# A change to a kernel

A Trainium2 kernel in Tile for eight cores. Each change is traced through the code before it is run; then its result is given, and at the end why.

## The inputs

From the reference program:

~~~python
kernel_name = 'mk_adaln_attn_ffn_d1_seqx_r8_fb44ea'
~~~

The reference program's inputs, by name, type and shape, before any split over the cores:

~~~text
x: bfloat16 [64, 32, 512]
cond_128: bfloat16 [64, 128]
fside_S_0: bfloat16 [32]
L0_cond_W0: bfloat16 [128, 128]
L0_cond_b0: bfloat16 [128]
L0_cond_W1: bfloat16 [128, 128]
L0_cond_b1: bfloat16 [128]
L0_cond_W2: bfloat16 [128, 8]
L0_cond_b2: bfloat16 [8]
L0_cond_weight: bfloat16 [8, 32, 32, 1]
L0_cond_bias_k: bfloat16 [8, 32]
L0_attn_Wq: bfloat16 [512, 512]
L0_attn_Wkv: bfloat16 [512, 32]
L0_attn_Wo: bfloat16 [512, 512]
L0_cond2_weight: bfloat16 [32, 8, 9]
L0_cond2_c_weight: bfloat16 [32, 128]
L0_ffn_W_org: bfloat16 [512, 512]
L0_ffn_lora_down: bfloat16 [8, 512, 64]
L0_ffn_lora_up: bfloat16 [8, 64, 512]
L0_ffn_lora_keys: bfloat16 [8, 128]
L0_ffn_Wq: bfloat16 [128, 512]
~~~

## The kernel

This version passes the check below.

~~~python
import ml_dtypes
import numpy as np
import concourse.bass as bass
from concourse import mybir
from concourse.libnrt import PhysicalAddress, logical_to_physical_core_id
from concourse.replica_groups import get_dma_mask_from_physical
BF = mybir.dt.bfloat16
FP = mybir.dt.float32
HF = mybir.dt.float16
ACTF = mybir.ActivationFunctionType
ALU = mybir.AluOpType
AX = mybir.AxisListType
ET = mybir.EngineType
def input_shard_spec():
    return {
        "x": (("core_a", "core_b", "hbm"), None, None),
        "cond_128": (("core_a", "core_b", "hbm"), None),
    }
def _const_tables():
    p = np.arange(128)
    a = np.zeros((128, 270), np.float32)
    a[:, 0:128] = np.eye(128)
    a[:, 128:132] = (p[:, None] // 32) == np.arange(4)[None, :]
    a[:, 132:136] = 0.25 * (((p[:, None] // 16) % 4) == np.arange(4)[None, :])
    a[:, 136:140] = ((p[:, None] % 32) // 8) == np.arange(4)[None, :]
    a[:, 140:142] = ((p[:, None] // 32) % 2) == np.arange(2)[None, :]
    a[:, 142:270] = (p[:, None] % 32) == (p[None, :] % 32)
    sel = np.zeros((8, 256), np.float32)
    for t in range(2):
        sel[:, 128 * t:128 + 128 * t] = np.arange(8)[:, None] == (4 * t + p[None, :] // 32)
    slopes = np.array([(2.0 ** (-0.25)) ** (i + 1) for i in range(32)], np.float32)
    q = np.arange(32)
    rel = (q[None, :] - q[:, None]).astype(np.float32)
    bias = slopes[None, :, None] * rel[:, None, :]
    bias = np.where((q[None, :] <= q[:, None])[:, None, :], bias, -1e30)
    hi = bias.astype(ml_dtypes.bfloat16)
    lo = np.where(bias > -1e29, bias - hi.astype(np.float32), 0.0)
    b = np.zeros((128, 512), np.float32)
    for j in range(2):
        hs = [8 * n + 4 * j + i for n in (0, 2, 1, 3) for i in range(4)]
        b[64 * j:64 * j + 32] = hi.astype(np.float32)[:, hs].reshape(32, 512)
        b[64 * j + 32:64 * j + 64] = lo[:, hs].reshape(32, 512)
    def split3(z):
        r = []
        for _ in range(3):
            w = z.astype(ml_dtypes.bfloat16).astype(np.float32)
            r.append(w)
            z = z - w
        return np.stack(r)
    c = np.zeros((70, 1152), np.float32)
    for gq in range(8):
        h = 8 * (0, 2, 1, 3)[gq % 4] + 4 * (gq // 4) + p // 32
        k = p % 32
        sl = slice(128 * gq, 128 * gq + 128)
        c[0:16, sl] = np.arange(16)[:, None] == (4 * (gq % 4) + p // 32)[None, :]
        c[32:64, sl] = q[:, None] == k[None, :]
        c[64:67, sl] = split3((slopes[h] * k).astype(np.float32))
        c[67:70, sl] = split3(-slopes[h])
    c[32:64, 1024:] = np.where(q[:, None] > (p % 32)[None, :], -1e30, 0.0)
    c[64:67, 1024:] = 1.0
    c[67:70, 1024:] = (p % 32)[None, :]
    return tuple(z.astype(ml_dtypes.bfloat16) for z in (a, b, sel, c))
def kernel(tc, ins, outs):
    nc = tc.nc
    v, s, g, t_, y_ = nc.vector, nc.scalar, nc.gpsimd, nc.tensor, nc.sync
    out = outs[0]
    ta, tb, ts, tl = _const_tables()
    ca_d = nc.inline_tensor(ta, name="const_a")
    cs_d = nc.inline_tensor(ts, name="const_s")
    cb_d = nc.inline_tensor(tb, name="const_b")
    cl_d = nc.inline_tensor(tl, name="const_l")
    with (
        tc.tile_pool(name="sb", bufs=1) as sb,
        tc.tile_pool(name="psum", bufs=1, space=bass.MemoryType.PSUM) as pp,
    ):
        def sbt(name, shape, dt=BF):
            return sb.tile(shape, dt, name=name, tag=name)
        def ps(t, shape=(128, 512), dt=FP):
            return pp.tile(list(shape), dt, name=f"w{t}", tag=f"w{t}", bufs=2)
        def ps2(t):
            return pp.tile([128, 1024], FP, name=f"S{t}", tag=f"S{t}", bufs=1)
        def bc(ap, dim, n):
            a = ap.unsqueeze(dim)
            sh = list(a.shape)
            sh[dim] = n
            return a.broadcast_to(sh)
        recv = [sbt("recv0", [128, 8, 512])] + [sbt(f"recv1{k}", [128, 8, 256]) for k in range(2)]
        osb = [sbt("osb0", [128, 512])] + [sbt(f"osb1{k}", [128, 256]) for k in range(2)]
        condT, cond = sbt("condT", [128, 8]), sbt("cond", [8, 128])
        W0, W1b, W2b = sbt("W0", [128, 128]), sbt("W1b", [128, 128]), sbt("W2b", [128, 8])
        W2 = sbt("W2", [128, 8], FP)
        b0, b1, b2 = sbt("b0", [1, 128]), sbt("b1", [1, 128]), sbt("b2", [1, 8])
        ca, cb, csel = sbt("ca", [128, 270]), sbt("cb", [128, 512]), sbt("csel", [8, 256])
        cl = sbt("cl", [70, 1152])
        p32, p32c = sbt("p32", [32, 8, 33]), sbt("p32c", [32, 201])
        x = [sbt(f"x{t}", [128, 512]) for t in range(2)]
        Wq, Wkv, Wo = sbt("Wq", [128, 4, 512]), sbt("Wkv", [128, 4, 32]), sbt("Wo", [128, 4, 512])
        Worg, down, up = sbt("Worg", [128, 4, 512]), sbt("down", [128, 8, 4, 64]), sbt("up", [128, 4, 512])
        Wqf, keys = sbt("Wqf", [128, 512]), sbt("keys", [8, 128])
        ones = sbt("ones", [128, 128])
        xp = [sbt(f"xp{t}", [128, 520]) for t in range(2)]
        ysr = [sbt(f"ysr{t}", [128, 4, 4, 32]) for t in range(2)]
        xr = ins["x"].rearrange("(t b) s h -> t (b s) h", t=2)
        dum = sbt("dum", [128, 1], FP)
        v.memset(dum[:], 0.0)
        v.memset(ones[:], 1.0)
        s.activation(dum[:], dum[:], ACTF.Gelu)
        y_.dma_start(out=condT[:], in_=ins["cond_128"].rearrange("b d -> d b"))
        y_.dma_start(out=W0[:], in_=ins["L0_cond_W0"][:, :])
        y_.dma_start(out=b0[:], in_=ins["L0_cond_b0"][:].unsqueeze(0))
        y_.dma_start(out=W1b[:], in_=ins["L0_cond_W1"][:, :])
        y_.dma_start(out=b1[:], in_=ins["L0_cond_b1"][:].unsqueeze(0))
        y_.dma_start(out=p32[:, :, 0:32], in_=ins["L0_cond_weight"].rearrange("k o i one -> o k (i one)"))
        y_.dma_start(out=ca[:], in_=ca_d[:, :])
        y_.dma_start(out=x[0][:], in_=xr[0])
        y_.dma_start(out=Wkv[:], in_=ins["L0_attn_Wkv"].rearrange("(c p) n -> p c n", p=128))
        y_.dma_start(out=x[1][:], in_=xr[1])
        y_.dma_start(out=cb[:], in_=cb_d[:, :])
        y_.dma_start(out=Wq[:], in_=ins["L0_attn_Wq"].rearrange("(c p) n -> p c n", p=128))
        y_.dma_start(out=cl[:], in_=cl_d[:, :])
        wor = ins["L0_attn_Wo"].rearrange("(n m e) o -> n e m o", n=2, m=4)
        for n in range(2):
            y_.dma_start(out=Wo[64 * n:64 * n + 64], in_=wor[n])
        y_.dma_start(out=Worg[:], in_=ins["L0_ffn_W_org"].rearrange("(c p) n -> p c n", p=128))
        y_.dma_start(out=down[:].rearrange("p e c r -> p e (c r)"),
                     in_=ins["L0_ffn_lora_down"].rearrange("e (p c) r -> p e (c r)", c=4))
        y_.dma_start(out=Wqf[:], in_=ins["L0_ffn_Wq"][:, :])
        y_.dma_start(out=up[:], in_=ins["L0_ffn_lora_up"].rearrange("(ch e) r o -> (e r) ch o", e=2))
        g.dma_start(out=W2b[:], in_=ins["L0_cond_W2"][:, :])
        g.dma_start(out=p32[:, :, 32], in_=ins["L0_cond_bias_k"].rearrange("k o -> o k"))
        g.dma_start(out=b2[:], in_=ins["L0_cond_b2"][:].unsqueeze(0))
        g.dma_start(out=csel[:], in_=cs_d[:, :])
        g.dma_start(out=p32c[:, 0:72], in_=ins["L0_cond2_weight"].rearrange("o i t -> o (i t)"))
        g.dma_start(out=p32c[:, 72:200], in_=ins["L0_cond2_c_weight"][:, :])
        g.dma_start(out=p32c[:, 200:201], in_=ins["fside_S_0"][:].unsqueeze(1))
        g.dma_start(out=cond[:], in_=ins["cond_128"][:, :])
        ident = ca[:, 0:128]
        m4, m8, mg, m2 = ca[:, 128:132], ca[:, 132:136], ca[:, 136:140], ca[:, 140:142]
        ind = ca[:, 142:270]
        with (
            tc.collective(replica_groups=[list(range(8))], shared_outs=[r[:] for r in recv], sems=3) as cc,
            tc.manual_schedule(engines={ET.PE, ET.Activation, ET.DVE, ET.Pool}),
        ):
            warm = ps2(1)
            def spin(n):
                for _ in range(n):
                    t_.matmul(warm[:, 0:128], lhsT=ones[:], rhs=ones[:], start=True, stop=True)
            spin(20)
            p1 = ps(0)
            t_.matmul(p1[:, 0:8], lhsT=W0[:], rhs=condT[:], start=True, stop=False)
            t_.matmul(p1[:, 0:8], lhsT=b0[:], rhs=ones[0:1, 0:8], start=False, stop=True)
            h1, h1h, h1l = sbt("h1", [128, 8], FP), sbt("h1h", [128, 8]), sbt("h1l", [128, 8])
            s.activation(h1h[:], p1[:, 0:8], ACTF.Gelu)
            s.activation(h1[:], p1[:, 0:8], ACTF.Gelu)
            v.tensor_tensor(h1l[:], h1[:], h1h[:], ALU.subtract)
            spin(5)
            p2 = ps(1)
            t_.matmul(p2[:, 0:8], lhsT=b1[:], rhs=ones[0:1, 0:8], start=True, stop=False)
            t_.matmul(p2[:, 0:8], lhsT=W1b[:], rhs=h1h[:], start=False, stop=False)
            t_.matmul(p2[:, 0:8], lhsT=W1b[:], rhs=h1l[:], start=False, stop=True)
            h2 = sbt("h2", [128, 8], FP)
            s.activation(h2[:], p2[:, 0:8], ACTF.Gelu)
            s.activation(dum[:], p2[:, 0:1], ACTF.Exp, scale=0.0)
            v.tensor_copy(W2[:], W2b[:])
            spin(3)
            p3 = ps(0)
            t_.matmul(p3[0:8, 0:8], lhsT=h2[:], rhs=W2[:], start=True, stop=False)
            t_.matmul(p3[0:8, 0:8], lhsT=ones[0:1, 0:8], rhs=b2[:], start=False, stop=True)
            prep = ps(1)
            t_.matmul(prep[:, 0:264], lhsT=ind[0:32], rhs=p32[:].rearrange("p k i -> p (k i)"), start=True, stop=True)
            spin(5)
            lm = sbt("lm", [8, 1], FP)
            v.tensor_reduce(lm[:], p3[0:8, 0:8], AX.X, ALU.max, negate=True)
            att16, ls, lr16 = sbt("att16", [8, 8], HF), sbt("ls", [8, 1], FP), sbt("lr16", [8, 1], HF)
            s.activation(att16[:], p3[0:8, 0:8], ACTF.Exp, bias=lm[:], accum_out=ls[:])
            prm = sbt("prm", [128, 8, 33])
            v.tensor_copy(prm[:].rearrange("p k i -> p (k i)"), prep[:, 0:264])
            with nc.allow_low_precision("softmax denominators in fp16, like the weights they scale"):
                v.reciprocal(lr16[:], ls[:])
            patt = ps(0)
            for t in range(2):
                t_.matmul(patt[:, 8 * t:8 * t + 8], lhsT=csel[:, 128 * t:128 * t + 128], rhs=att16[:],
                          start=True, stop=True)
            for t in range(2):
                t_.matmul(patt[:, 16 + t:17 + t], lhsT=csel[:, 128 * t:128 * t + 128], rhs=lr16[:],
                          start=True, stop=True)
            spin(14)
            aggT, dagb = [], []
            attc = sbt("attc", [128, 18], FP)
            lrs = attc[:, 16:18]
            m4r = sbt("m4r", [128, 2, 4], FP)
            for t in range(2):
                tmp = sbt(f"aggtmp{t}", [128, 8, 33], FP)
                if t == 0:
                    v.tensor_tensor(tmp[:], prm[:], bc(patt[:, 0:8], 2, 33), ALU.mult)
                    v.tensor_copy(attc[:], patt[:, 0:18])
                else:
                    g.tensor_tensor(tmp[:], prm[:], bc(attc[:, 8:16], 2, 33), ALU.mult)
                agg = sbt(f"agg{t}", [128, 33], FP)
                v.tensor_reduce(agg[:], tmp[:].rearrange("p k i -> p i k"), AX.X, ALU.add)
                if t == 0:
                    v.tensor_tensor(m4r[:], bc(m4, 1, 2), bc(lrs, 2, 4), ALU.mult)
                agt = sbt(f"agt{t}", [128, 32], FP)
                v.transpose(agt[:], agg[:, 0:32])
                ags = sbt(f"ags{t}", [128, 1], FP)
                v.tensor_tensor(ags[:], agg[:, 32:33], lrs[:, t:t + 1], ALU.mult)
                ab = sbt(f"aggT{t}", [128, 4, 32], HF)
                v.tensor_tensor(ab[:], bc(agt[:], 1, 4), bc(m4r[:, t, :], 2, 32), ALU.mult)
                aggT.append(ab)
                db = sbt(f"dagb{t}", [128, 128], HF)
                s.activation(db[:], ident, ACTF.Copy, scale=ags[:])
                dagb.append(db)
            WkR = sbt("WkR", [128, 4, 128])
            for c in range(4):
                g.tensor_copy(WkR[:, c, :].rearrange("p (h d) -> p h d", h=8), bc(Wkv[:, c, 0:16], 1, 8))
            Rm = [[sbt(f"Rm{t}{j}", [70, 128]) for j in range(2)] for t in range(2)]
            Vb = [sbt(f"Vb{t}", [128, 4, 68]) for t in range(2)]
            for t in range(2):
                g.tensor_copy(Vb[t][:, :, 64:68], bc(m4, 1, 4))
                g.memset(xp[t][:, 0:4], 0.0)
                g.memset(xp[t][:, 516:520], 0.0)
            g.dma_start(out=keys[:], in_=ins["L0_ffn_lora_keys"][:, :])
            for t in range(2):
                g.memset(ysr[t][:], 0.0)
            for t in range(2):
                for j in range(2):
                    g.tensor_copy(Rm[t][j][:], cl[:, 1024:1152])
            S = [None, None]
            st = [dict(), dict()]
            def stage_sb(t):
                sp = ps2(t)
                for hf in range(2):
                    t_.matmul(sp[:, hf * 512:(hf + 1) * 512], lhsT=ind[64 * hf:64 * hf + 64],
                              rhs=cb[64 * hf:64 * hf + 64], start=True, stop=True, skip_group_check=True)
                S[t] = sp
            def stage_a(t):
                pcT = ps(t)
                for c in range(4):
                    cs_ = slice(c * 128, (c + 1) * 128)
                    t_.matmul(pcT[:, cs_], lhsT=x[t][:, cs_], rhs=aggT[t][:].rearrange("p b o -> p (b o)"),
                              start=(c == 0), stop=True, skip_group_check=True)
                t_.matmul(pcT[:].rearrange("p (c n) -> p c n", c=4), lhsT=ones[:], rhs=bc(dagb[t][:], 1, 4),
                          start=False, stop=True, skip_group_check=True)
                cT = sbt(f"cT{t}", [128, 4, 128], HF)
                s.copy(cT[:, 0:2].rearrange("p c n -> p (c n)"), pcT[:, 0:256])
                if t == 0:
                    s.copy(cT[:, 2:4].rearrange("p c n -> p (c n)"), pcT[:, 256:512])
                else:
                    v.tensor_copy(cT[:, 2:4].rearrange("p c n -> p (c n)"), pcT[:, 256:512])
                st[t]["cT"] = cT
            def stage_kv(t):
                cT = st[t]["cT"]
                pkv = ps(t)
                for c in range(4):
                    t_.matmul(pkv[:, 0:128], lhsT=WkR[:, c, :], rhs=cT[:, c, :],
                              start=(c == 0), stop=(c == 3))
                for c in range(4):
                    t_.matmul(pkv[:, 128:144], lhsT=cT[:, c, :], rhs=Wkv[:, c, 16:32], start=(c == 0), stop=(c == 3))
                Kb = sbt(f"Kb{t}", [128, 4, 4, 32], HF)
                v.tensor_tensor(Kb[:], bc(pkv[:, 0:128].rearrange("p (b k) -> p b k", b=4), 2, 4),
                                bc(bc(m8, 1, 4), 3, 32), ALU.mult)
                Ve = sbt(f"Ve{t}", [128, 4, 16], HF)
                Vp = sbt(f"Vp{t}", [128, 16], HF)
                s.copy(Vp[:], pkv[:, 128:144])
                g.tensor_tensor(Ve[:], bc(Vp[:], 1, 4), bc(m4, 2, 16), ALU.mult)
                st[t].update(Ve=Ve, Kb=Kb)
            def stage_q(t, j):
                cT = st[t]["cT"]
                if j == 0:
                    st[t].update(pq=ps(t), qT=sbt(f"qT{t}", [128, 4, 128], HF))
                pq, qT = st[t]["pq"], st[t]["qT"]
                for i in (2 * j, 2 * j + 1):
                    n = (0, 2, 1, 3)[i]
                    for c in range(4):
                        t_.matmul(pq[:, i * 128:(i + 1) * 128], lhsT=Wq[:, c, n * 128:(n + 1) * 128],
                                  rhs=cT[:, c, :], start=(c == 0), stop=(c == 3))
                s.copy(qT[:, 2 * j:2 * j + 2].rearrange("p c n -> p (c n)"), pq[:, 256 * j:256 * j + 256])
            def stage_v(t):
                pv = ps(t)
                t_.matmul(pv[:, 0:64], lhsT=ind, rhs=st[t]["Ve"][:].rearrange("p b d -> p (b d)"), start=True, stop=True)
                Vr = sbt(f"Vr{t}", [128, 4, 16], HF)
                s.copy(Vr[:].rearrange("p b d -> p (b d)"), pv[:, 0:64])
                g.tensor_tensor(Vb[t][:, :, 0:64].rearrange("p b (h d) -> p b h d", h=4), bc(Vr[:], 2, 4),
                                bc(bc(m4, 1, 4), 3, 16), ALU.mult)
            def stage_s(t):
                qT, Kb = st[t]["qT"], st[t]["Kb"]
                for n in range(4):
                    for hf in range(2):
                        for b in range(4):
                            o = hf * 512 + n * 128
                            t_.matmul(S[t][32 * b:32 * b + 32, o:o + 128],
                                      lhsT=qT[64 * hf:64 * hf + 64, n, 32 * b:32 * b + 32],
                                      rhs=Kb[64 * hf:64 * hf + 64, b].rearrange("p h k -> p (h k)"),
                                      start=False, stop=True, skip_group_check=True)
            def stage_stq(t):
                qT, Kb = st[t]["qT"], st[t]["Kb"]
                ST = [ps(t), ps(t)]
                for b in range(4):
                    for j in range(2):
                        t_.matmul(ST[j][:].rearrange("p (n q) -> p n q", n=4)[:, :, 32 * b:32 * b + 32],
                                  lhsT=Kb[64 * j:64 * j + 64, b].rearrange("p h k -> p (h k)"),
                                  rhs=qT[64 * j:64 * j + 64, :, 32 * b:32 * b + 32],
                                  start=(b == 0), stop=True, skip_group_check=True)
                st[t]["ST"] = ST
                st[t]["AT"] = [sbt(f"AT{t}{j}", [128, 4, 128]) for j in range(2)]
            def stage_max(t, j):
                mx = sbt(f"mx{t}{j}", [128, 16])
                s3 = S[t][:].rearrange("p (h k) -> p h k", h=32)
                with nc.allow_low_precision("row max rounded to bf16"):
                    v.tensor_reduce(mx[:], s3[:, 16 * j:16 * j + 16], AX.X, ALU.max, negate=True)
                st[t][f"mx{j}"] = mx
            def stage_mt(t, j):
                mx = st[t][f"mx{j}"]
                pm = S[t][:, 512 * j:512 * j + 64].bitcast(BF)
                t_.transpose(pm[0:16, 0:128], mx[:], ident)
                s.copy(Rm[t][j][0:16, :], pm[0:16, 0:128])
            def stage_ep(t, j):
                ST = st[t]["ST"][j]
                for k in range(4):
                    gq = 4 * j + k
                    t_.matmul(ST[:, 128 * k:128 * k + 128], lhsT=cl[:, 128 * gq:128 * gq + 128], rhs=Rm[t][j][:],
                              start=False, stop=True, skip_group_check=True)
            def stage_ea(t, j):
                s.activation(st[t]["AT"][j][:].rearrange("p g n -> p (g n)"), st[t]["ST"][j][:], ACTF.Exp)
            def stage_av(t, j):
                AT = st[t]["AT"][j]
                if j == 0:
                    st[t]["pO"] = ps2(t)
                    st[t]["oT"] = sbt(f"oT{t}", [128, 4, 128])
                pO = st[t]["pO"]
                for k in range(4):
                    for b in range(4):
                        t_.matmul(pO[32 * b:32 * b + 32, 512 * j + 68 * k:512 * j + 68 * k + 68],
                                  lhsT=AT[:, k, 32 * b:32 * b + 32], rhs=Vb[t][:, b, :],
                                  start=True, stop=True, skip_group_check=True)
            def stage_n(t, j):
                po = st[t]["pO"][:, 512 * j:512 * j + 272].rearrange("p (g n) -> p g n", g=4)
                rD = sbt(f"rD{t}{j}", [128, 4, 4], FP)
                v.reciprocal(rD[:], po[:, :, 64:68])
                on = sbt(f"on{t}{j}", [128, 256])
                v.tensor_tensor(on[:].rearrange("p (g h d) -> p g h d", g=4, h=4),
                                po[:, :, 0:64].rearrange("p g (h d) -> p g h d", h=4), bc(rD[:], 3, 16), ALU.mult)
                st[t][f"on{j}"] = on
            def stage_ot(t, j):
                on, oT = st[t][f"on{j}"], st[t]["oT"]
                pt = ps(t, (128, 1024), BF)
                for k in range(2):
                    t_.transpose(pt[:, 128 * k:128 * k + 128], on[:, 128 * k:128 * k + 128], ident)
                s.copy(oT[:, j::2], pt[:, 0:256].rearrange("p (c n) -> p c n", c=2))
            def stage_o(t):
                oT = st[t]["oT"]
                px = ps(t)
                for c in (0, 2, 1, 3):
                    t_.matmul(px[:], lhsT=oT[:, c, :], rhs=Wo[:, c, :], start=(c == 0), stop=(c == 3))
                v.tensor_tensor(xp[t][:, 4:516], px[:], x[t][:], ALU.add)
            def stage_conv(t):
                yT = sbt(f"yT{t}", [128, 4, 128])
                py = ps2(t)
                for c in range(4):
                    for tt in range(-1, 9):
                        for r in range(2):
                            rs = slice(64 * r, 64 * r + 64)
                            o = py[:, 512 * r + 66 * c:512 * r + 66 * c + 66]
                            if tt < 0:
                                t_.matmul(o, lhsT=ones[rs, :], rhs=dctx[t][rs, :], start=True, stop=False)
                            else:
                                t_.matmul(o, lhsT=xp[t][rs, c + tt:c + tt + 509:4], rhs=Wc[rs, tt, :],
                                          start=False, stop=(tt == 8))
                for r in range(2):
                    pv = py[:, 512 * r:512 * r + 264].rearrange("p (c n) -> p c n", c=4)
                    v.tensor_copy(ysr[t][:, :, 2 * r:2 * r + 2, 0], pv[:, :, 64:66])
                    s.copy(yT[:, :, 64 * r:64 * r + 64], pv[:, :, 0:64])
                st[t]["yT"] = yT
            def stage_pc(t):
                co = st[t]["co"]
                pC = ps(t)
                for c in range(4):
                    t_.matmul(pC[:, 4 * c:4 * c + 4], lhsT=co[:, 2 * c:2 * c + 2, :].rearrange("p e r -> p (e r)"),
                              rhs=ident[:, 0:128:32], start=True, stop=True)
                Cc = sbt(f"Cc{t}", [128, 16], FP)
                v.tensor_copy(Cc[:], pC[:, 0:16])
                st[t]["Cc"] = Cc
            def stage_router(t):
                pl = ps(t)
                for c in range(4):
                    t_.matmul(pl[:, 0:8], lhsT=ysr[t][:, c].rearrange("p b o -> p (b o)"), rhs=G[:, c, :],
                              start=(c == 0), stop=(c == 3))
                rm = sbt(f"rm{t}", [128, 1], FP)
                v.tensor_reduce(rm[:], pl[:, 0:8], AX.X, ALU.max, negate=True)
                re = sbt(f"re{t}", [128, 8], FP)
                rsum = sbt(f"rsum{t}", [128, 1], FP)
                s.activation(re[:], pl[:, 0:8], ACTF.Exp, bias=rm[:], accum_out=rsum[:])
                rr = sbt(f"rr{t}", [128, 1], FP)
                v.reciprocal(rr[:], rsum[:])
                co = sbt(f"co{t}", [128, 8, 64])
                v.tensor_scalar(co[:], bc(re[:], 2, 64), rr[:], None, ALU.mult)
                st[t]["co"] = co
            def stage_h(t):
                yT = st[t]["yT"]
                ph = ps(t)
                for n in range(4):
                    for c in range(4):
                        t_.matmul(ph[:, n * 128:(n + 1) * 128],
                                  lhsT=downc[:, c, n * 128:(n + 1) * 128], rhs=yT[:, c, :],
                                  start=(c == 0), stop=(c == 3))
                st[t]["ph"] = ph
            def stage_hs(t):
                ph, Cc = st[t]["ph"], st[t]["Cc"]
                hs = sbt(f"hs{t}", [128, 4, 128])
                v.tensor_tensor(hs[:].rearrange("p c (b n) -> p (c b) n", b=4),
                                ph[:].rearrange("p (cb n) -> p cb n", n=32), bc(Cc[:], 2, 32), ALU.mult)
                st[t]["hs"] = hs
            def stage_base(t):
                yT = st[t]["yT"]
                po = ps2(t)
                for c in range(4):
                    t_.matmul(po[:, 0:512], lhsT=yT[:, c, :], rhs=WoT[:, c, :], start=(c == 0), stop=(c == 3))
                st[t]["po"] = po
            def stage_out(t):
                po, hs = st[t]["po"], st[t]["hs"]
                pieces = [(0, 0, 512)] if t == 0 else [(1, 0, 256), (2, 256, 512)]
                for k, lo_, hi_ in pieces:
                    for c in range(4):
                        t_.matmul(po[:, lo_:hi_], lhsT=hs[:, c, :], rhs=up[:, c, lo_:hi_], start=False, stop=(c == 3),
                                  skip_group_check=True)
                    v.tensor_tensor(osb[k][:], po[:, lo_:hi_], xp[t][:, 4 + lo_:4 + hi_], ALU.add)
            def send(pieces, first):
                for arm in tc.SwitchCoreId([ET.Pool], n=128):
                    r = arm.logical % 8
                    root = logical_to_physical_core_id(arm.logical - r, arm.pa.node_id)
                    rpa = PhysicalAddress.from_phys(root)
                    for k in pieces:
                        if r != 0:
                            cc.remote_dma(recv[k][:, r], osb[k][:], pid=rpa.pnc, routing_id=rpa.rid,
                                          dma_engine_mask=get_dma_mask_from_physical(arm.pa.phys, root),
                                          remote_sem=cc.sems[k])
                        else:
                            if first and k == pieces[0]:
                                cc.wait_entry_barrier(synchronizes=[])
                            tot = sum(
                                bin(get_dma_mask_from_physical(
                                    logical_to_physical_core_id(arm.logical + q, arm.pa.node_id), arm.pa.phys)).count("1")
                                for q in range(1, 8))
                            cc.wait_inc(cc.sems[k], tot, acquire=[recv[k][:]])
            cj = [sbt(f"cj{t}", [128, 128], FP) for t in range(2)]
            prm2 = sbt("prm2", [128, 457])
            ETr, Wc = sbt("convET", [128, 9, 32]), sbt("Wc", [128, 9, 66])
            E = sbt("convE", [128, 9, 4, 8])
            wsum = sbt("wsum", [128, 9], FP)
            dctx = [sbt(f"dctx{t}", [128, 66]) for t in range(2)]
            cs = [sbt(f"cs{t}", [128, 1], FP) for t in range(2)]
            def prep_conv_a():
                pm = ps(1)
                t_.matmul(pm[:, 0:201], lhsT=ind[0:32], rhs=p32c[:], start=True, stop=True, skip_group_check=True)
                for t in range(2):
                    t_.matmul(pm[:, 201 + 128 * t:329 + 128 * t], lhsT=csel[:, 128 * t:128 * t + 128], rhs=cond[:],
                              start=True, stop=True)
                s.copy(prm2[:], pm[:, 0:457])
                wv = prm2[:, 0:72].rearrange("p (i t) -> p t i", i=8)
                g.tensor_tensor(E[:], bc(wv, 2, 4), bc(bc(mg, 1, 9), 3, 8), ALU.mult)
                for t in range(2):
                    g.tensor_tensor(cj[t][:], prm2[:, 201 + 128 * t:329 + 128 * t], prm2[:, 72:200], ALU.mult)
            def prep_conv_b():
                v.transpose(ETr[:].rearrange("p t o -> p (t o)"), E[:].rearrange("p t a b -> p (t a b)"))
                g.tensor_tensor(Wc[:, :, 0:64].rearrange("p t (b o) -> p t b o", b=2), bc(ETr[:], 2, 2),
                                bc(bc(m2, 1, 9), 3, 32), ALU.mult)
            def prep_conv_c():
                v.tensor_reduce(wsum[:], ETr[:], AX.X, ALU.add)
                g.tensor_tensor(Wc[:, :, 64:66], bc(wsum[:], 2, 2), bc(m2, 1, 9), ALU.mult)
            def prep_ctx(t):
                v.tensor_reduce(cs[t][:], cj[t][:], AX.X, ALU.add)
            def prep_dctx(t):
                g.tensor_tensor(cs[t][:], cs[t][:], prm2[:, 200:201], ALU.add)
                for r in range(2):
                    rs = slice(64 * r, 64 * r + 64)
                    g.tensor_scalar(dctx[t][rs, 0:64], ident[rs, rs], cs[t][rs], None, ALU.mult)
                g.tensor_scalar(dctx[t][:, 64:66], m2, cs[t][:], None, ALU.mult)
            G = sbt("G", [128, 4, 8])
            def prep_router(t):
                pk = ps(t)
                t_.matmul(pk[:, 0:8], lhsT=keys[:], rhs=ident[0:8, 0:8], start=True, stop=True)
                kT = sbt("kT", [128, 8])
                s.copy(kT[:], pk[:, 0:8])
                for c in range(4):
                    t_.matmul(pk[:, 64 + 8 * c:72 + 8 * c], lhsT=Wqf[:, c::4], rhs=kT[:], start=True, stop=True)
                s.activation(G[:].rearrange("p c e -> p (c e)"), pk[:, 64:96], ACTF.Copy,
                             scale=float(1.0 / (32.0 * np.sqrt(128.0))))
            WoT = sbt("WoT", [128, 4, 512])
            downc = sbt("downc", [128, 4, 512])
            def prep_wot(c):
                pw = ps(c % 2, (128, 1024), BF)
                for oc in range(4):
                    t_.transpose(pw[:, oc * 128:(oc + 1) * 128], Worg[:, oc, c::4], ident)
                s.copy(WoT[:, c, :], pw[:, 0:512])
            stage_a(0)
            stage_sb(0)
            stage_a(1)
            stage_kv(0)
            stage_q(0, 0)
            stage_q(0, 1)
            stage_kv(1)
            prep_conv_a()
            stage_q(1, 0)
            stage_s(0)
            stage_q(1, 1)
            stage_v(0)
            stage_stq(0)
            stage_max(0, 0)
            prep_conv_b()
            stage_max(0, 1)
            stage_sb(1)
            stage_v(1)
            stage_mt(0, 0)
            stage_s(1)
            stage_ep(0, 0)
            stage_mt(0, 1)
            stage_stq(1)
            stage_max(1, 0)
            stage_max(1, 1)
            stage_ea(0, 0)
            stage_ep(0, 1)
            stage_mt(1, 0)
            stage_ea(0, 1)
            stage_ep(1, 0)
            stage_av(0, 0)
            stage_mt(1, 1)
            stage_ea(1, 0)
            stage_ep(1, 1)
            stage_av(0, 1)
            for t in range(2):
                prep_ctx(t)
            prep_dctx(0)
            stage_n(0, 0)
            stage_ea(1, 1)
            stage_n(0, 1)
            stage_ot(0, 0)
            stage_av(1, 0)
            stage_n(1, 0)
            stage_ot(0, 1)
            stage_av(1, 1)
            stage_n(1, 1)
            prep_conv_c()
            stage_o(0)
            stage_ot(1, 0)
            stage_ot(1, 1)
            for c in range(4):
                g.tensor_copy(downc[:, c, :].rearrange("p (e r) -> p e r", e=8), down[:, :, c, :])
            prep_dctx(1)
            stage_o(1)
            prep_router(0)
            prep_wot(1)
            prep_wot(0)
            stage_conv(0)
            stage_router(0)
            prep_wot(3)
            prep_wot(2)
            stage_h(0)
            stage_pc(0)
            stage_base(0)
            stage_hs(0)
            stage_out(0)
            send([0], True)
            stage_conv(1)
            stage_router(1)
            stage_h(1)
            stage_pc(1)
            stage_base(1)
            stage_hs(1)
            stage_out(1)
            send([1, 2], False)
        o4 = out.rearrange("(r t b) s h -> t (b s) r h", r=8, t=2)
        for arm in tc.SwitchCoreId([ET.SP], n=128):
            if arm.logical % 8 == 0:
                for k, t, lo_, hi_ in ((0, 0, 0, 512), (1, 1, 0, 256), (2, 1, 256, 512)):
                    y_.dma_start(out=o4[t][:, 0, lo_:hi_], in_=osb[k][:])
                    y_.dma_start(out=o4[t][:, 1:8, lo_:hi_], in_=recv[k][:, 1:8])
~~~

## The check

Each version is built for the chip and then run in the instruction-level simulator with its race detector on. The run must end, and the outputs must be finite and agree with the reference within bounds. A version can fail by a data race, a semaphore race, a deadlock, NaN or inf, wrong values, a read of memory that it has not written, or a refusal by the build. The simulator fills memory that was never written with NaN and refuses most reads of bytes that still belong to an earlier tile. Tile gives a tile its slot at its first write; tiles of one tag take their slots in the order in which the code first writes them, while other ready work may be reordered; a deadlock over slots is found when the kernel is built.

## Change 1, to the kernel above

~~~diff
--- before.py
+++ after.py
@@ -84,8 +84,8 @@
             sh = list(a.shape)
             sh[dim] = n
             return a.broadcast_to(sh)
-        recv = [sbt("recv0", [128, 8, 512])] + [sbt(f"recv1{k}", [128, 8, 256]) for k in range(2)]
-        osb = [sbt("osb0", [128, 512])] + [sbt(f"osb1{k}", [128, 256]) for k in range(2)]
+        recv = [sbt(f"recv{k}", [128, 8, 256]) for k in range(4)]
+        osb = [sbt(f"osb{k}", [128, 256]) for k in range(4)]
         condT, cond = sbt("condT", [128, 8]), sbt("cond", [8, 128])
         W0, W1b, W2b = sbt("W0", [128, 128]), sbt("W1b", [128, 128]), sbt("W2b", [128, 8])
         W2 = sbt("W2", [128, 8], FP)
@@ -138,7 +138,7 @@
         m4, m8, mg, m2 = ca[:, 128:132], ca[:, 132:136], ca[:, 136:140], ca[:, 140:142]
         ind = ca[:, 142:270]
         with (
-            tc.collective(replica_groups=[list(range(8))], shared_outs=[r[:] for r in recv], sems=3) as cc,
+            tc.collective(replica_groups=[list(range(8))], shared_outs=[r[:] for r in recv], sems=4) as cc,
             tc.manual_schedule(engines={ET.PE, ET.Activation, ET.DVE, ET.Pool}),
         ):
             warm = ps2(1)
@@ -234,47 +234,48 @@
                               rhs=cb[64 * hf:64 * hf + 64], start=True, stop=True, skip_group_check=True)
                 S[t] = sp
             def stage_a(t):
-                pcT = ps(t)
-                for c in range(4):
-                    cs_ = slice(c * 128, (c + 1) * 128)
-                    t_.matmul(pcT[:, cs_], lhsT=x[t][:, cs_], rhs=aggT[t][:].rearrange("p b o -> p (b o)"),
-                              start=(c == 0), stop=True, skip_group_check=True)
-                t_.matmul(pcT[:].rearrange("p (c n) -> p c n", c=4), lhsT=ones[:], rhs=bc(dagb[t][:], 1, 4),
-                          start=False, stop=True, skip_group_check=True)
                 cT = sbt(f"cT{t}", [128, 4, 128], HF)
-                s.copy(cT[:, 0:2].rearrange("p c n -> p (c n)"), pcT[:, 0:256])
-                if t == 0:
-                    s.copy(cT[:, 2:4].rearrange("p c n -> p (c n)"), pcT[:, 256:512])
-                else:
-                    v.tensor_copy(cT[:, 2:4].rearrange("p c n -> p (c n)"), pcT[:, 256:512])
+                for j in range(2):
+                    pcT = ps(t)
+                    for k in range(2):
+                        c = 2 * j + k
+                        t_.matmul(pcT[:, 128 * k:128 * k + 128], lhsT=x[t][:, c * 128:(c + 1) * 128],
+                                  rhs=aggT[t][:].rearrange("p b o -> p (b o)"),
+                                  start=(k == 0), stop=True, skip_group_check=True)
+                    t_.matmul(pcT[:, 0:256].rearrange("p (c n) -> p c n", c=2), lhsT=ones[:], rhs=bc(dagb[t][:], 1, 2),
+                              start=False, stop=True, skip_group_check=True)
+                    (s.copy, v.tensor_copy)[j](cT[:, 2 * j:2 * j + 2].rearrange("p c n -> p (c n)"), pcT[:, 0:256])
                 st[t]["cT"] = cT
+            pkvs = []
             def stage_kv(t):
                 cT = st[t]["cT"]
-                pkv = ps(t)
+                if t == 0:
+                    pkvs.append(ps2(1))
+                pkv = pkvs[0][:, 512 * t:512 * t + 512]
                 for c in range(4):
                     t_.matmul(pkv[:, 0:128], lhsT=WkR[:, c, :], rhs=cT[:, c, :],
                               start=(c == 0), stop=(c == 3))
                 for c in range(4):
                     t_.matmul(pkv[:, 128:144], lhsT=cT[:, c, :], rhs=Wkv[:, c, 16:32], start=(c == 0), stop=(c == 3))
                 Kb = sbt(f"Kb{t}", [128, 4, 4, 32], HF)
+                Vp = sbt(f"Vp{t}", [128, 16], HF)
+                Ve = sbt(f"Ve{t}", [128, 4, 16], HF)
                 v.tensor_tensor(Kb[:], bc(pkv[:, 0:128].rearrange("p (b k) -> p b k", b=4), 2, 4),
                                 bc(bc(m8, 1, 4), 3, 32), ALU.mult)
-                Ve = sbt(f"Ve{t}", [128, 4, 16], HF)
-                Vp = sbt(f"Vp{t}", [128, 16], HF)
-                s.copy(Vp[:], pkv[:, 128:144])
+                v.tensor_copy(Vp[:], pkv[:, 128:144])
                 g.tensor_tensor(Ve[:], bc(Vp[:], 1, 4), bc(m4, 2, 16), ALU.mult)
                 st[t].update(Ve=Ve, Kb=Kb)
             def stage_q(t, j):
                 cT = st[t]["cT"]
                 if j == 0:
-                    st[t].update(pq=ps(t), qT=sbt(f"qT{t}", [128, 4, 128], HF))
-                pq, qT = st[t]["pq"], st[t]["qT"]
-                for i in (2 * j, 2 * j + 1):
-                    n = (0, 2, 1, 3)[i]
+                    st[t]["qT"] = sbt(f"qT{t}", [128, 4, 128], HF)
+                pq, qT = ps(t), st[t]["qT"]
+                for i in range(2):
+                    n = j + 2 * i
                     for c in range(4):
                         t_.matmul(pq[:, i * 128:(i + 1) * 128], lhsT=Wq[:, c, n * 128:(n + 1) * 128],
                                   rhs=cT[:, c, :], start=(c == 0), stop=(c == 3))
-                s.copy(qT[:, 2 * j:2 * j + 2].rearrange("p c n -> p (c n)"), pq[:, 256 * j:256 * j + 256])
+                s.copy(qT[:, 2 * j:2 * j + 2].rearrange("p c n -> p (c n)"), pq[:, 0:256])
             def stage_v(t):
                 pv = ps(t)
                 t_.matmul(pv[:, 0:64], lhsT=ind, rhs=st[t]["Ve"][:].rearrange("p b d -> p (b d)"), start=True, stop=True)
@@ -368,8 +369,9 @@
                                           start=False, stop=(tt == 8))
                 for r in range(2):
                     pv = py[:, 512 * r:512 * r + 264].rearrange("p (c n) -> p c n", c=4)
-                    v.tensor_copy(ysr[t][:, :, 2 * r:2 * r + 2, 0], pv[:, :, 64:66])
-                    s.copy(yT[:, :, 64 * r:64 * r + 64], pv[:, :, 0:64])
+                    e = (s.copy, v.tensor_copy)[r]
+                    e(yT[:, :, 64 * r:64 * r + 64], pv[:, :, 0:64])
+                    e(ysr[t][:, :, 2 * r:2 * r + 2, 0], pv[:, :, 64:66])
                 st[t]["yT"] = yT
             def stage_pc(t):
                 co = st[t]["co"]
@@ -414,16 +416,19 @@
                 yT = st[t]["yT"]
                 po = ps2(t)
                 for c in range(4):
-                    t_.matmul(po[:, 0:512], lhsT=yT[:, c, :], rhs=WoT[:, c, :], start=(c == 0), stop=(c == 3))
+                    for k in range(2):
+                        t_.matmul(po[:, 512 * k:512 * k + 256], lhsT=yT[:, c, :], rhs=WoT[:, c, 256 * k:256 * k + 256],
+                                  start=(c == 0), stop=(c == 3))
                 st[t]["po"] = po
             def stage_out(t):
                 po, hs = st[t]["po"], st[t]["hs"]
-                pieces = [(0, 0, 512)] if t == 0 else [(1, 0, 256), (2, 256, 512)]
-                for k, lo_, hi_ in pieces:
+                for k in range(2):
+                    cs_ = slice(256 * k, 256 * k + 256)
                     for c in range(4):
-                        t_.matmul(po[:, lo_:hi_], lhsT=hs[:, c, :], rhs=up[:, c, lo_:hi_], start=False, stop=(c == 3),
-                                  skip_group_check=True)
-                    v.tensor_tensor(osb[k][:], po[:, lo_:hi_], xp[t][:, 4 + lo_:4 + hi_], ALU.add)
+                        t_.matmul(po[:, 512 * k:512 * k + 256], lhsT=hs[:, c, :], rhs=up[:, c, cs_],
+                                  start=False, stop=True, skip_group_check=True)
+                    v.tensor_tensor(osb[2 * t + k][:], po[:, 512 * k:512 * k + 256],
+                                    xp[t][:, 4 + 256 * k:260 + 256 * k], ALU.add)
             def send(pieces, first):
                 for arm in tc.SwitchCoreId([ET.Pool], n=128):
                     r = arm.logical % 8
@@ -499,15 +504,15 @@
             stage_q(0, 0)
             stage_q(0, 1)
             stage_kv(1)
-            prep_conv_a()
             stage_q(1, 0)
             stage_s(0)
             stage_q(1, 1)
-            stage_v(0)
             stage_stq(0)
             stage_max(0, 0)
+            stage_max(0, 1)
+            stage_v(0)
+            prep_conv_a()
             prep_conv_b()
-            stage_max(0, 1)
             stage_sb(1)
             stage_v(1)
             stage_mt(0, 0)
@@ -559,7 +564,7 @@
             stage_base(0)
             stage_hs(0)
             stage_out(0)
-            send([0], True)
+            send([0, 1], True)
             stage_conv(1)
             stage_router(1)
             stage_h(1)
@@ -567,10 +572,12 @@
             stage_base(1)
             stage_hs(1)
             stage_out(1)
-            send([1, 2], False)
+            send([2, 3], False)
         o4 = out.rearrange("(r t b) s h -> t (b s) r h", r=8, t=2)
         for arm in tc.SwitchCoreId([ET.SP], n=128):
             if arm.logical % 8 == 0:
-                for k, t, lo_, hi_ in ((0, 0, 0, 512), (1, 1, 0, 256), (2, 1, 256, 512)):
+                for k in range(4):
+                    t, lo_ = k // 2, 256 * (k % 2)
+                    hi_ = lo_ + 256
                     y_.dma_start(out=o4[t][:, 0, lo_:hi_], in_=osb[k][:])
                     y_.dma_start(out=o4[t][:, 1:8, lo_:hi_], in_=recv[k][:, 1:8])
~~~

### Trace

1. Hunks in order.
 - `recv`/`osb`: four pieces of 256 columns replace one of 512 and two of 256.
 - `sems=3` becomes `sems=4`.
 - `stage_a`: two `ps(t)` tiles of 256 used columns replace one of 512; the second copy goes to DVE.
 - `stage_kv`: `pkv` leaves tag `w{t}` for the halves of one `ps2(1)` tile (tag S1); `Vp` is copied by DVE.
 - `stage_q`: one `ps(t)` per `j`; index `n = j + 2 * i`.
 - `stage_conv`: bank r=0 is read by ACT, bank r=1 by DVE.
 - `stage_base`/`stage_out`: output is split over both banks of `po`.
 - Order: `prep_conv_a` moves down, `stage_max(0, 1)` moves up, `stage_v(0)` moves after `stage_stq(0)`.
 - `send` and the output loop use pieces 0..3.

2. Space and piece indices. Per partition `recv` was 8192 + 2·4096 = 16384 bytes and is now 4·4096 = 16384. `osb` is 1024 + 2·512 = 2048 before and 4·512 = 2048 after. PSUM tags are unchanged: w0 and w1 with two banks each, S0 and S1 with two banks each, eight in all. Output trips: k=0 gives t=0, 0:256; k=1 gives t=0, 256:512; k=3 gives t=1, 256:512. `stage_out` writes `osb[2 * t + k]`, so all four pieces are filled before `send([0, 1], True)` and `send([2, 3], False)`. The indices agree.

3. Semaphores. `cc.sems[k]` is indexed with k = 0..3 and four exist. Each `wait_inc(cc.sems[k], tot, ...)` acquires its own `recv[k]`, so no two pieces share a count. The entry barrier still runs on `first and k == pieces[0]`, k = 0, the first wait. Nothing is left open here.

4. `stage_a`, t=0. For j=0, k=0 starts columns 0:128 and clears the bank's bits; k=1 writes 128:256 with start False onto clear bits and overwrites. By the Trainium skill's PSUM page, a matmul without the first flag overwrites where the bit is clear and adds where it is set, so the `ones`/`dagb` matmul over 0:256 then adds to both blocks. For j=1, c = 2 and 3, written into `cT[:, 2:4]`. The broadcast is [128, 2, 128], matching the output. The two tiles occupy the two w0 slots; the earlier w0 tile `patt` is last read by `v.tensor_copy(attc[:], patt[:, 0:18])`, long before. Values and slots hold.

5. `stage_kv` on S1. Does the new `ps2(1)` tile block or get blocked? Its predecessor in S1 is `warm`, last written by `spin(14)`, earlier on PE. Its successor is `stage_sb(1)`, written after `stage_kv(1)`. Its readers are `Kb0`, `Vp0`, `Kb1`, `Vp1`, all on DVE and all traced before `stage_max(0, 0)`. So `stage_sb(1)` can wait for them without depending on anything later. t=0 uses bank 0 and t=1 uses bank 1, so DVE reads of t=0 do not meet PE writes of t=1. The second group's start at 128:144 clears bits only, after the first group is complete. GpSimd reads `Vp` in SBUF, not PSUM.

6. `stage_q`. Old `(0, 2, 1, 3)[i]` gave 0, 2 for j=0 and 1, 3 for j=1. New: j=0 gives n = 0, 2; j=1 gives n = 1, 3. The copy of `pq[:, 0:256]` goes to `qT[:, 2 * j:2 * j + 2]`, as before.

7. `stage_conv`, `stage_base` and `stage_out`. The copies write SBUF `yT` and `ysr` at disjoint slices, one engine per bank. `stage_base` starts k=0 in the first bank and k=1 in the second, so neither start clears the other's bits. `stage_out` adds onto set bits in each bank. This stands.

8. Order of w0 tiles. How do the two slots of tag w0 turn over with the new order? Running the code from `stage_a(0)`: pcT j=0, pcT j=1, pq j=0 (`stage_q(0, 0)`), pq j=1 (`stage_q(0, 1)`), then `stage_stq(0)` takes `ST = [ps(t), ps(t)]`, then `stage_v(0)` takes `pv = ps(t)`.
 - pq j=0 waits for the ACT copy of pcT j=0; pq j=1 for the DVE copy of pcT j=1.
 - ST[0] and ST[1] wait for the two ACT copies into `qT`. Both w0 slots then belong to ST.
 - `pv` needs a third w0 tile, so it needs ST[0] released.

9. When is ST[0] released? Its accessors are the `stage_stq(0)` matmuls, `stage_ep(0, 0)` (`t_.matmul(ST[:, 128 * k:...], ..., start=False`), and `stage_ea(0, 0)` (`s.activation(... st[t]["ST"][j][:] ..., ACTF.Exp)`). ST[1] has `stage_ep(0, 1)` and `stage_ea(0, 1)`, later still. The call list is now: `stage_stq(0)`, `stage_max(0, 0)`, `stage_max(0, 1)`, `stage_v(0)`, `prep_conv_a()`, `prep_conv_b()`, `stage_sb(1)`, `stage_v(1)`, `stage_mt(0, 0)`, `stage_s(1)`, `stage_ep(0, 0)`.
 So the matmul of `stage_v(0)` stands before `stage_ep(0, 0)` on PE.

10. Could PE go past it? `tc.manual_schedule(engines={ET.PE, ET.Activation, ET.DVE, ET.Pool})` names PE, so PE keeps the written order. The cycle is then: `pv` matmul waits for the slot of ST[0]; that slot waits for `stage_ea(0, 0)`; that waits for `stage_ep(0, 0)`; that stands behind the `pv` matmul on PE. In the former order `stage_v(0)` came before `stage_stq(0)`, so `pv` was read out by `s.copy(Vr[:]...)` and freed before ST[1] needed its slot. Nothing in the diff gives `pv` another tag or raises `bufs=2`.

11. w1 for comparison: pcT, pcT, pq, pq, pm (`prep_conv_a`), pv (`stage_v(1)`), then ST(1) in `stage_stq(1)`. Here `stage_v(1)` still precedes `stage_stq(1)`, and `pm` is drained by `s.copy(prm2[:], ...)`. `prep_conv_b` still follows `prep_conv_a`, so `E` is written before the transpose. No cycle on w1.

12. Weighing. Arithmetic, banks, semaphores and pieces closed. The w0 cycle of steps 8 to 10 does not depend on timing: two slots, two live ST tiles, and a third tile demanded on PE ahead of the instructions that end the first two. A slot deadlock is found when the kernel is built, before any value is computed. The remaining doubt is only whether the manual order binds PE as its name states. The forecast is a deadlock over tag w0 at `stage_v(0)`.

Verdict before the run: it deadlocks (chance of passing: 5 in 100).

### Result

The version deadlocked.

~~~text
concourse.bass_interp.DeadlockException: Deadlock detected!
Tile w0_468 (needed by I-469, InstMatmult from kernel.py::281) is waiting for a slot of tag 'w0' (without tag= or offset=, a tile's tag is its name) of pool 'psum' (bufs=2); all of that tag's slots are held by w0_452, w0_453.
If the tiles on a line above must be live at the same time, raise bufs= for their tag or give some of them another tag.
Core 0, ins I-471, InstTensorCopy from kernel.py::283 deadlocked waiting for instruction I-469, InstMatmult from kernel.py::281 to complete in instruction I-471
Core 0, ins I-472, InstTensorTensor from kernel.py::284 deadlocked waiting for instruction I-471, InstTensorCopy from kernel.py::283 to complete in instruction I-472
Core 0, ins I-474, InstMatmult from kernel.py::459 deadlocked waiting for instruction I-469, InstMatmult from kernel.py::281 to start in instruction I-474
Core 0, ins I-475, InstMatmult from kernel.py::461 deadlocked waiting for instruction I-474, InstMatmult from kernel.py::459 to start in instruction I-475
Core 0, ins I-476, InstMatmult from kernel.py::461 deadlocked waiting for instruction I-475, InstMatmult from kernel.py::461 to start in instruction I-476
Core 0, ins I-476, InstMatmult from kernel.py::461 deadlocked waiting for instruction I-474, InstMatmult from kernel.py::459 to start in instruction I-476
Core 0, ins I-477, InstTensorCopy from kernel.py::463 deadlocked waiting for instruction I-475, InstMatmult from kernel.py::461 to complete in instruction I-477
Core 0, ins I-477, InstTensorCopy from kernel.py::463 deadlocked waiting for instruction I-474, InstMatmult from kernel.py::459 to complete in instruction I-477
Core 0, ins I-477, InstTensorCopy from kernel.py::463 deadlocked waiting for instruction I-476, InstMatmult from kernel.py::461 to complete in instruction I-477
Core 0, ins I-477, InstTensorCopy from kernel.py::463 deadlocked waiting for instruction I-471, InstTensorCopy from /opt
~~~

## Trying a fix

Steps 8 to 10 found this fault. `w0_468` is `pv` of `stage_v(0)`, first written by matmul `I-469`; `w0_452` and `w0_453` are `ST[0]` and `ST[1]`. The repair must write and drain `pv` before `stage_stq(0)` takes both slots; the moves of both other stages can stay.

~~~diff
--- before.py
+++ after.py
@@ -508,8 +508,8 @@
             stage_s(0)
             stage_q(1, 1)
+            stage_v(0)
             stage_stq(0)
             stage_max(0, 0)
             stage_max(0, 1)
-            stage_v(0)
             prep_conv_a()
             prep_conv_b()
~~~

`pv` now follows the two `pq` tiles of tag w0, whose ACT copies come earlier. `ST[0]` and `ST[1]` then need only the second `pq` copy and the `Vr` copy, neither of which depends on `ST`. Tag w1 already has `stage_v(1)` before `stage_stq(1)`, and S1 frees through earlier DVE reads. No byte or slot count changes. The remaining risk is a hidden fault in the new banks, conv copies or four-piece send, which the deadlock kept from running. Chance of passing: 91 in 100.

The patched version passed the check.

The run confirms the repair: with `stage_v(0)` ahead of `stage_stq(0)`, the build and the simulation end with values in bounds; the patched version was not run on a chip. The patch cures the fault for the check. It gives up only the change's move of `stage_v(0)`, so on PE the `pv` matmul, which needs `Ve`, stands before the `stage_stq(0)` matmuls again. The other hunks passed together, none tested alone. The try's "must" is stricter than the rule: a place for `stage_v(0)` after `stage_ea(0, 0)`, or a free slot of another tag, could also break the cycle.

## Why change 1 failed

The rule is that a tile's first writer waits until a slot of its tag is free. Under `tc.manual_schedule` on `ET.PE`, neither the instructions that free the slot nor any that they wait for may therefore stand behind that writer on PE. Here `stage_ea(0, 0)` frees the slot on ACT, and it waits for `stage_ep(0, 0)`, which stands behind the `pv` matmul on PE. It comes from the message and from `bufs=2`. Before the change `pv` was written and copied to `Vr` ahead of ST[1], so the tag never had to hold three live tiles.

On a chip. The build stops while the instructions are being ordered, so no program exists and nothing reaches a chip.

The trace in hindsight. The forecast of a deadlock was right, for the real cause. Steps 8 to 10 decided it: counted from `stage_a(0)`, six `w0` tiles precede `pv`, and the last two stay held past its matmul. Step 2's sentence on the filled pieces holds only pair by pair: `osb[0]` and `osb[1]` are filled before `send([0, 1], True)`, and `osb[2]` and `osb[3]` only before `send([2, 3], False)`. Recounted: `recv` is 16384 bytes and `osb` 2048 on both sides, PSUM takes eight banks, and `n` is 0, 2 and then 1, 3.

Step 12's open doubt, whether the manual order binds PE, is settled by the reported wait of I-474 for I-469 to start. The places closed in steps 3 to 7 and 11 reached no run in the failing version; the patched version keeps those lines and the `w1` list of step 11, and passed.

To carry over. When a change reorders stages that draw on one small tile tag under a manual schedule, list the tag's tiles in first-write order and check that the instructions which release each new tile's slot, on whatever engine, neither stand behind its first writer in a fixed engine order nor wait for anything that does. Tiles held across several later stages, as the two ST here, can use up the tag.
